# A change to a kernel

A Trainium2 kernel in raw Bass. Each change is traced through the code before it is run; then its result is given, and at the end why.

## The inputs

From the reference program:

~~~python
kernel_name = 'mk_xattn_ffn_d2_seqx_r4_28ab5e'
~~~

The reference program's inputs, by name, type and shape:

~~~text
x: float32 [4, 512, 256]
ctx_1024: float32 [4, 512, 256]
L0_xattn_Wq: float32 [256, 256]
L0_xattn_bq: float32 [256]
L0_xattn_Wk: float32 [256, 256]
L0_xattn_bk: float32 [256]
L0_xattn_Wv: float32 [256, 256]
L0_xattn_bv: float32 [256]
L0_xattn_Er: float32 [512, 16]
L0_ffn_ln1_w: float32 [256]
L0_ffn_ln1_b: float32 [256]
L0_ffn_ln2_w: float32 [256]
L0_ffn_ln2_b: float32 [256]
L0_ffn_Wqkv: float32 [256, 768]
L0_ffn_bqkv: float32 [768]
L0_ffn_Wo: float32 [256, 256]
L0_ffn_bo: float32 [256]
L0_ffn_gate_W: float32 [256, 8]
L0_ffn_fc1_w: float32 [8, 1024, 256]
L0_ffn_fc1_b: float32 [8, 1024]
L0_ffn_fc2_w: float32 [8, 256, 1024]
L0_ffn_fc2_b: float32 [8, 256]
L1_xattn_Wq: float32 [256, 16, 64]
L1_xattn_bq: float32 [16, 64]
L1_xattn_Wk: float32 [256, 16, 64]
L1_xattn_bk: float32 [16, 64]
L1_xattn_Wv: float32 [256, 16, 64]
L1_xattn_bv: float32 [16, 64]
L1_xattn_Wo: float32 [16, 64, 256]
L1_xattn_bo: float32 [256]
L1_ffn_router_w: float32 [16, 256]
L1_ffn_router_b: float32 [16]
L1_ffn_expert_w: float32 [16, 256, 256]
~~~

## The kernel

This version passes the check below. Parts that the changes do not touch are left out, as marked.

~~~python
from contextlib import ExitStack
import concourse.bass as bass
from concourse import mybir
ALU = mybir.AluOpType
ACT = mybir.ActivationFunctionType
AX = mybir.AxisListType
F32 = mybir.dt.float32
F32R = mybir.dt.float32r
BF16 = mybir.dt.bfloat16
I32 = mybir.dt.int32
P = 128
D = 256
DK = D // P
B, S = 4, 512
T = B * S
TB = T // P
RT = S // P
H0, DH0 = 16, 16
HG = P // DH0
HH = H0 // HG
IT = P // HG
VW0 = DH0 + 1
# ... lines 23 to 26 left out
HP = H1 // 2
# ... lines 28 to 34 left out
NT0 = TOP0 * T // P + E0
NTAB = TB + E0 * E0 + NT0 + E0
# ... lines 37 to 42 left out
NG = len(GROUPS)
LAST_UNIT = [max(i for i, (hh, r, _, _) in enumerate(ALL_UNITS) if (hh, r) == g) for g in GROUPS]
PV_AT = [[] for _ in range(NUA + 3)]
for _g in range(NG):
    _first = LAST_UNIT[_g] + 3
    _n = max(LAST_UNIT[_g + 1] - LAST_UNIT[_g] - 1, 2) if _g + 1 < NG else 1
    for _h in range(HG):
        PV_AT[_first + _h * _n // HG].append((_g, _h))
PV_DONE = [max(n for n, at in enumerate(PV_AT) if (g, HG - 1) in at) for g in range(NG)]
Q_AT, SPREAD_AT, QLO_AT, SEL_AT = 0, (1, 3, 5, 7), 8, (9, 11, 12, 14, 15, 17, 18, 20)
HQ = 4
HGS = H0 // HQ
NJ = B * HGS
NSU = RT * HQ
AHEAD = 4
Q_STEP, OT_STEP, MX_STEP = 4, 8, 13
M_USES = [("q", 0), ("q", 1), ("mx", 0)]
for _n in range(NJ + 1):
    M_USES += [("q", _n + 2)] * (_n + 2 < NJ) + [("ot", _n - 1)] * (_n >= 1) + [("mx", _n + 1)] * (_n + 1 < NJ)
# ... lines 62 to 69 stand in the diff
def build(nc, A, out):
    with ExitStack() as ctx:
        sem = lambda name: ctx.enter_context(nc.semaphore(name))
        base = nc.sbuf_base + 31 & ~31
        at = [base]
        def region(nbytes):
            o = at[0]
            at[0] += nbytes + 31 & ~31
            assert at[0] <= nc.sbuf_usable_end, at[0]
            return o
        def place(name, shape, dt, o=None):
            n = 1
            for s in shape[1:]:
                n *= s
            nbytes = n * (2 if dt == BF16 else 4)
            return nc.alloc_sbuf_tensor_at(name, shape, dt, offset=region(nbytes) if o is None else o)
        KB = 1024
        X = place("X", [P, TB, D], F32)
# ... lines 88 to 91 left out
        rVE = region(TB * H0 * VW0 * 4)
# ... lines 93 to 99 left out
        VE = place("VE", [P, TB, H0, VW0], F32, rVE)
        RB = place("RB", [P, HH, S // 8, 8, HG], F32, rR1)
# ... lines 102 to 104 left out
        QB = place("QB", [P, HH, S, HG], F32, rQB)
# ... lines 106 to 108 left out
        WFq = place("WFq", [P, DK, HGS * P], F32, rWF)
        WFk = place("WFk", [P, DK, HGS * P], F32, rWF + 4 * KB)
        WFv = place("WFv", [P, DK, D], F32, rQS)
        WO = place("WO", [P, DK, D], F32, rQS + 2 * KB)
        KP = place("KP", [P, HGS, T], F32, rQB)
        QP = [place(f"QP{i}", [P, S], F32, rKT + 2 * KB * i) for i in range(3)]
        MX = [place(f"MX{i}", [P, RT, P], F32, rKT + 6 * KB + 2 * KB * i) for i in range(2)]
        OS = [place(f"OS{i}", [P, S], F32, rKT + 10 * KB + 2 * KB * i) for i in range(2)]
        maskw = place("maskw", [P, S], F32, rKT + 14 * KB)
        PTf = [place(f"PTf{i}", [P, HQ, S], F32, rPT + 8 * KB * i) for i in range(3)]
# ... lines 119 to 121 left out
        sel = place("sel", [P, HG, P], F32R, rQS + 4 * KB)
        sel_f = place("sel_f", [P, HG, P], F32, rQB)
# ... lines 124 to 134 left out
        B1t = place("B1t", [P, NT0, FK], F32, rPT + 32 * KB)
# ... lines 136 to 138 left out
        pick = place("pick", [P, NT0, E0], F32, rWF + 2 * KB)
        prod = place("prod", [P, NT0, E0], F32, rWF + 4 * KB)
# ... lines 141 to 146 left out
        te_f = place("te_f", [P, NT0], F32)
        te = place("te", [P, NT0], I32)
# ... lines 149 to 152 left out
        K1hi = place("K1hi", [P, HP, S], F32R, rQB)
        K1lo = place("K1lo", [P, HP, S], F32R, rWF)
# ... lines 155 to 157 left out
        QBlo = [place(f"QBlo{i}", [P, S, 2], F32R, rKT + 8 * KB + 4 * KB * i) for i in range(2)]
        q1hi = place("q1hi", [P, S], F32R, rPT + 24 * KB)
        q1lo = place("q1lo", [P, S], F32R, rPT + 26 * KB)
        PT1 = [place(f"PTb{i}", [P, RT, 2 * P], F32, rPT + 8 * KB + 4 * KB * i) for i in range(2)]
        O1T = [place(f"O1T{i}", [P, 8, P], F32, rPT + 16 * KB + 4 * KB * i) for i in range(2)]
        rows1 = place("rows1", [P, H1 * DH1 + D], F32, rW0)
        WE = place("WE", [P, DK, E1, D], F32, rQB)
        NThi = place("NThi", [P, DK, T], F32R, rR1)
        NTlo = place("NTlo", [P, DK, T], F32R, rR1 + 16 * KB)
        WEhi = [place(f"WEhi{i}", [P, DK, 2 * D], F32R, rPT + 4 * KB * i) for i in range(2)]
        WElo = [place(f"WElo{i}", [P, DK, 2 * D], F32R, rPT + 8 * KB + 4 * KB * i) for i in range(2)]
        RW = place("RW", [P, DK, E1], F32)
        GW = place("GW", [P, DK, E0], F32)
        fc2b = place("fc2b", [E0, D], F32)
        rb_row = place("rb_row", [P, E1], F32)
        idf = place("idf", [P, P], F32)
        idb = place("idb", [P, P], BF16)
        maskb = place("maskb", [P, 8, P], BF16)
# ... lines 176 to 181 stand in the diff
        sd = place("sd", [P, TB], F32)
        rstd = place("rstd", [P, TB], F32)
        nm = place("nm", [P, 16], F32)
        rec = place("rec", [P, 8], F32)
        rec16 = place("rec16", [P, RT * HQ], F32)
        tmp = place("tmp", [P, P], F32)
        eps_c = place("eps_c", [P, 1], F32)
        lg = place("lg", [P, TB, E1 + 8], F32)
        lg2 = place("lg2", [P, TB, E1 + 8], F32)
        top = place("top", [P, TB, 8], F32)
        gat = place("gat", [P, TB, E1], F32)
        gA = place("gA", [P, TB], F32)
        gB = place("gB", [P, TB], F32)
        gC = place("gC", [P, TB], F32)
        gT = place("gT", [E0, TB, P], F32, rQS)
        PS = [ctx.enter_context(nc.psum_tensor(f"PS{i}", [P, 512], F32)) for i in range(8)]
        SC, TR, OB, G = PS[0:3], PS[3:5], PS[5], PS[6:8]
        NAT, STB, OUT, MB = PS[0:3], PS[3:6], PS[6], PS[7]
        HQ8 = P // HQ
        xs = nc.dram_tensor("pair_tokens", (NT0 * P, D), F32, kind="Internal").ap()
        ys = nc.dram_tensor("pair_outputs", (NT0 * P, D), F32, kind="Internal").ap()
        ld = {k: sem("ld_" + k) for k in
# ... lines 204 to 209 stand in the diff
        chain = sem("dve_chain")
        s_out = sem("s_out")
        KV1 = HP + 2 * RT
        PER1 = HP + KV1 + 3 * RT
        USE, N_USE = {}, {}
        n_use = 0
        for name, n in [("kv0", 24), ("ln0", TB), ("q0", B * 2 * (1 + HG)), ("ln1", TB), ("kvf", 2 * NJ),
                        ("ont", TB), ("wo", TB), ("ln2", TB), ("rt0", 1), ("rank", 1), ("gt", 4), ("kv1", KV1), ("ln3", TB),
                        ("p1", B * PER1 - KV1), ("ln4", TB), ("rt1", 1)]:
            USE[name], N_USE[name] = n_use, n
            n_use += n
        def slot(name, j, b=0, per=0):
            u = USE[name] + j
            return u % 2, u // 2 + b * (per // 2)
        def kv1_use(b):
            return ("kv1", 0, 0, 0) if isinstance(b, int) and b == 0 else ("p1", HP, b - 1, PER1)
        def wo1_at(final):
            return HP if final else HP + KV1
# ... lines 228 to 249 left out
        ln_sem = {t: {k: sem(f"ln{t}_{k}") for k in ("var", "sd", "nrm")} for t in range(5)}
        ln_sem["h"] = {k: sem(f"lnh_{k}") for k in ("var", "sd", "nrm")}
# ... lines 252 to 272 left out
        f_mr = sem("f_bank_read")
# ... lines 274 to 288 left out
        s_xz = sem("pair_tokens_zeroed")
# ... lines 290 to 303 left out
            SUMS += [(tb, 0), (tb - 1, 1)]
        SUMS += [(TB - 1, 1)]
        block = ctx.enter_context(nc.Block())
        @block.sync
        def _(sp):
            sp.dma_start(CT0[:], A["ctxT"].rearrange("(k p) t -> p k t", p=P)).then_inc(ld["ctx0"], 16)
            for i, w in enumerate(("wq0T", "wk0T", "wv0T")):
                sp.dma_start(W0[:, i], A[w].rearrange("(k p) n -> p k n", p=P)).then_inc(ld["w0"], 16)
            for dst, src in ((cols[:], A["cols"]), (idf[:], A["ident"]), (hm4[:], A["hm4"]), (hm8[:], A["hm8"]),
                             (sel_f[:], A["sel"]), (mask_f[:], A["maskc"])):
                sp.dma_start(dst, src).then_inc(ld["const"], 16)
            for i, r in enumerate(("bv0", "bvf", "bof")):
                sp.dma_start(rows0[:, i], A[r].partition_broadcast(P)).then_inc(ld["const"], 16)
            sp.dma_start(X[:], A["x"].rearrange("(t p) d -> p t d", p=P)).then_inc(ld["x"], 16)
            sp.wait_ge(s_er0, 1)
            for g in range(HG):
                sp.dma_start(ErS[DH0 * g:DH0 * g + DH0, g:g + S], A["ErT"]).then_inc(ld["er"], 16)
            sp.wait_ge(s_zero, 1)
# ... lines 322 to 329 stand in the diff
            sp.dma_start(rb_row[:], A["rb"].partition_broadcast(P)).then_inc(ld["late"], 16)
            sp.dma_start(B1[:], A["fc1b"]).then_inc(ld["late"], 16)
            def expert_weights(e):
                sp.dma_start(EW[:, e, 0:DK * F0].rearrange("p (k f) -> p k f", k=DK),
                             A["fc1T"][e].rearrange("(k p) f -> p k f", p=P)).then_inc(ld["ew"], 16)
# ... lines 335 to 343 stand in the diff
            sp.wait_ge(f_pv, NJ * RT)
            for e in (6, 7):
                expert_weights(e)
            sp.wait_ge(f_mr, M_AT["ot", NJ - 1] + 1)
            expert_weights(2)
            wait_all_stored(sp, "ont")
            expert_weights(4)
            wait_all_stored(sp, "wo")
            sp.dma_start(rconst[:], A["rconst"]).then_inc(ld["route"], 16)
            sp.dma_start(rtab[:], A["rtab"]).then_inc(ld["route"], 16)
            sp.wait_ge(s_xh, TB)
            sp.wait_ge(ln_sem[2]["nrm"], TB)
            expert_weights(3)
            wait_stored(sp, "rt0", 0)
            expert_weights(5)
            def load_tokens(j, s):
                sp.dma_start(xin[s][:], xs[bass.ds(j * P, P), :]).then_inc(s_xin[s], 16)
            def store_outputs(j, s):
# ... lines 362 to 374 left out
            with sp.Fori(1, NT0 // 2 - 1) as jp:
                for s in range(2):
                    moe0_tile(2 * jp + s, s)
            moe0_tile(NT0 - 2, 0, last=True)
            moe0_tile(NT0 - 1, 1, last=True)
            store_outputs(NT0 - 1, 1)
            def context(b):
                sp.dma_start(CTb[:], A["ctxT"].rearrange("(k p) t -> p k t", p=P)[:, :, bass.ds(b * S, S)])\
                    .then_inc(ld["ctx1"], 16)
            context(0)
            for i, w, name in ((1, "wk1", "w1kv"), (2, "wv1", "w1kv"), (0, "wq1", "w1")):
                sp.dma_start(W1[:, i], A[w].rearrange("(k p) n -> p k n", p=P)).then_inc(ld[name], 16)
            sp.wait_ge(s_yst[0], 16 * (NT0 // 2))
            sp.wait_ge(s_yst[1], 16 * (NT0 // 2))
            sp.dma_start(rows1[:, 0:H1 * DH1], A["bv1"].partition_broadcast(P)).then_inc(ld["rows1"], 16)
            sp.dma_start(rows1[:, H1 * DH1:], A["bo1"].partition_broadcast(P)).then_inc(ld["rows1"], 16)
            sp.dma_start(WO1[:], A["wo1"].rearrange("(k p) n -> p k n", p=P)).then_inc(ld["w1"], 16)
            wait_all_written(sp, "kv1", 0)
            context(1)
            with sp.Fori(1, B - 1) as b:
                wait_all_written(sp, "p1", HP, b - 1, PER1)
                context(b + 1)
            i, k = slot("p1", B * PER1 - KV1 - 1)
            sp.wait_ge(g_full[i], k + 1)
            for name, e0, e1 in (("we0", 0, 2), ("we", 2, E1)):
                for k in range(DK):
                    sp.dma_start(WE[:, k, e0:e1], A["we"][e0:e1, k * P:k * P + P, :].rearrange("e p n -> p e n"))\
                        .then_inc(ld[name], 16)
            sp.wait_ge(s_m1, TB * E1 + 2 * TB)
            for i in range(4):
                sp.dma_start(out.rearrange("(t p) d -> p t d", p=P)[:, 4 * i:4 * i + 4], X[:, 4 * i:4 * i + 4])\
                    .then_inc(s_out, 16)
            sp.wait_ge(s_out, 64)
        @block.gpsimd
        def _(pool):
# ... lines 410 to 416 stand in the diff
            for k in range(NJ * RT):
                pool.wait_ge(f_ex, HQ * (k + 1))
                diag = PTf[k % 3][:, :, 0:P]
                nc.gpsimd.affine_select(diag, diag, [[0, HQ], [1, P]], ALU.is_ge, 0.0, base=0, channel_multiplier=-1)\
                    .then_inc(f_ca, 1)
            for tb in range(TB):
                wait_stored(pool, "wo", tb)
                nc.gpsimd.tensor_tensor(X[:, tb], X[:, tb], Hs[:, tb], ALU.add).then_inc(s_xh, 1)
            pool.wait_ge(s_xz, 16 * (NT0 // 8))
            pool.wait_ge(s_e["idx"], 2)
            for tb in range(TB):
                for i in range(TOP0):
                    pool.indirect_dma_start(xs, bass.IndirectOffsetOnAxis(pos[i][:, tb:tb + 1], 0), NM[:, tb, :],
                                            None).then_inc(s_xs, 16)
            for s in range(2):
                pool.wait_ge(s_yst[s], 16 * (NT0 // 2))
            for tb in range(TB):
                for i in range(TOP0):
# ... lines 435 to 438 left out
            for tb in range(TB):
                pool.wait_ge(ln_sem[3]["nrm"], tb + 1)
# ... lines 441 to 447 left out
        def _(pe):
# ... lines 449 to 463 left out
            def ln_transposes(t, name, src):
                for tb in range(TB):
                    bank = bank_for_write(pe, name, tb)
                    pe.wait_ge(ln_sem[t]["nrm"], tb + 1)
# ... lines 468 to 470 left out
            def queries0(name, hh, b, w):
                per, j = HH * (1 + HG if name == "q0" else 1), hh * (1 + HG if name == "q0" else 1)
                bank = bank_for_write(pe, name, j, b, per)
                wrote(project(bank, lambda k: w(k, hh), lambda k: NT[:, k, bass.ds(b * S, S)], S), name, j)
            def repeat0(hh, b, h):
                per, j = HH * (1 + HG), hh * (1 + HG) + 1 + h
# ... lines 477 to 491 left out
            def attention0(a, b, rel, last):
                def scores(n):
                    hh, r, t0, tiles = ALL_UNITS[n]
                    if n % NU == 0:
                        if rel:
                            wait_stored(pe, "q0", hh * (1 + HG) + HG, b, HH * (1 + HG))
                            wait_stored(pe, "q0", hh * (1 + HG) + HG - 1, b, HH * (1 + HG))
# ... lines 499 to 526 left out
                def values(g, h):
# ... lines 528 to 532 left out
                    for c in range(r + 1):
                        lhsT = PT[r % 2][:, c].rearrange("p s (i h) -> p (s i) h", h=HG)[:, :, h]
                        rhs = VE[:, bass.ds(b * RT + c, 1), hh * HG + h, :]
                        ins = mm(OB[:, h * VW0:h * VW0 + VW0], lhsT, rhs,
                                 start=(c == 0), stop=(c == r), skip_group_check=True)
                    if h == HG - 1:
# ... lines 539 to 542 left out
                        scores(n)
                    if 2 <= n < NUA + 2:
                        transposes(n - 2)
                    for g, h in PV_AT[n]:
                        values(g, h)
            WQ0 = lambda k, hh: W0[:, 0, k, hh * P:hh * P + P]
            pe.wait_ge(ld["ctx0"], 16)
            pe.wait_ge(ld["w0"], 48)
            keys_values("kv0", lambda k, hh: W0[:, 1, k, hh * P:hh * P + P], lambda k: W0[:, 2, k, :],
                        lambda k, b: CT0[:, k, b * S:b * S + S], lambda k, tb: CT0[:, k, tb * P:tb * P + P])
            pe.wait_ge(ld["const"], 16 * 9)
            ln_transposes(0, "ln0", lambda tb: nrm[:, tb % 4])
            pe.wait_ge(ld["er"], 16 * HG)
            pe.wait_ge(s_init, 5)
            queries0("q0", 0, 0, WQ0)
            for h in range(HG):
                repeat0(0, 0, h)
            with pe.Fori(0, B - 1) as b:
# ... lines 561 to 568 stand in the diff
                bank = bank_for_write(pe, "kvf", n)
                wrote(project(bank, lambda k: WFk[:, k, g * P:g * P + P],
                              lambda k: NT[:, k, b * S:b * S + S], S), "kvf", n)
            for tb in range(TB):
                bank = bank_for_write(pe, "kvf", NJ + tb)
                wrote(project(bank, lambda k: NT[:, k, tb * P:tb * P + P], lambda k: WFv[:, k, :], D), "kvf", NJ + tb)
            wait_all_stored(pe, "kvf")
            def scores_f(g):
                n, u = divmod(g, NSU)
                r, j = u // HQ, (u + 2) % HQ
                if u == 0:
                    pe.wait_ge(f_mr, M_AT["q", n] + 1)
                if g >= 3:
                    pe.wait_ge(f_max, g - 2)
                b, hg = divmod(n, HGS)
                w, o = P * (r + 1), HQ8 * j
                mm(NAT[g % 3][:, 0:w], QP[n % 3][o:o + DH0, r * P:r * P + P],
                   KP[o:o + DH0, hg, b * S:b * S + w], start=True, stop=True).then_inc(f_nat, 1)
            def scores_t(s):
                n, u = divmod(s, NSU)
                c, j = divmod(u, HQ)
                if u == 0:
                    pe.wait_ge(f_mr, M_AT["mx", n] + 1)
                if s >= 3:
                    pe.wait_ge(f_ex, s - 2)
                b, hg = divmod(n, HGS)
                o = HQ8 * j
                mm(STB[s % 3][:, 0:S - c * P], KP[o:o + DH0 + 1, hg, b * S + c * P:b * S + c * P + P],
                   QP[n % 3][o:o + DH0 + 1, c * P:S], start=True, stop=True).then_inc(f_st, 1)
            def values_f(n, c):
# ... lines 599 to 601 left out
                b, hg = divmod(n, HGS)
                for j in range(HQ):
                    last = mm(OUT[HQ8 * j:HQ8 * j + VW0, c * P:S], VE[:, b * RT + c, hg * HQ + j, :],
# ... lines 605 to 607 left out
            def queries_f(n):
                m = M_AT["q", n]
                b, hg = divmod(n, HGS)
                if m:
                    pe.wait_ge(f_mr, m)
                project(MB, lambda k: WFq[:, k, hg * P:hg * P + P], lambda k: NT[:, k, b * S:b * S + S], S)\
                    .then_inc(f_mw, 1)
            def max_to_rows(n):
                pe.wait_ge(f_mr, M_AT["mx", n])
                pe.wait_ge(f_max, n * NSU + NSU)
                for r in range(RT):
                    last = nc.tensor.transpose(MB[:, r * P:r * P + P], MX[n % 2][:, r, :], idf[:])
                last.then_inc(f_mw, 1)
            def out_to_tokens(n):
                pe.wait_ge(f_mr, M_AT["ot", n])
                pe.wait_ge(f_os, n + 1)
                for r in range(RT):
                    last = nc.tensor.transpose(MB[:, r * P:r * P + P], OS[n % 2][:, r * P:r * P + P], idf[:])
# ... lines 626 to 632 left out
            for n in range(NJ + 1):
                for u in range(NSU):
# ... lines 635 to 641 left out
                    if n < NJ and u in (7, 11, 15):
                        values_f(n, u // HQ - 1)
# ... lines 644 to 649 left out
            for tb in range(TB):
                bank = bank_for_write(pe, "ont", tb)
                pe.wait_ge(f_mr, M_AT["ot", NJ - 1] + 1)
# ... lines 653 to 655 left out
            for tb in range(TB):
                bank = bank_for_write(pe, "wo", tb)
                wait_stored(pe, "ont", tb)
                wrote(project(bank, lambda k: NT[:, k, tb * P:tb * P + P], lambda k: WO[:, k, :], D), "wo", tb)
# ... lines 660 to 732 left out
            with pe.Fori(1, NT0 // 2 - 1) as jp:
                for s in range(2):
                    moe0_tile(2 * jp + s, s, 16 * jp + 16 + 16 * s)
            moe0_tile(NT0 - 2, 0, 16 * (NT0 // 2))
            moe0_tile(NT0 - 1, 1, 0, last=True)
            e_last = expert_of(NT0 - 1)
            pe.wait_ge(s_e["ys"], NT0 - 1)
            down(NT0 - 1, e_last)
            def keys_values1(b):
                name, at, turn, per = kv1_use(b)
                pe.wait_ge(ld["ctx1"], b * 16 + 16)
                for m in range(HP):
                    bank = bank_for_write(pe, name, at + m, turn, per)
                    wrote(project(bank, lambda k: W1[:, 1, k, m * P:m * P + P],
                                  lambda k: CTb[:, k, :], S), name, at + m)
                for r in range(RT):
                    for hf in range(2):
                        j = at + HP + 2 * r + hf
# ... lines 751 to 758 left out
            def attention1(b, final=False):
# ... lines 760 to 763 left out
                def scores(n):
# ... lines 765 to 769 left out
                    for k, (q, keys) in enumerate(((QBhi, K1hi), (QBhi, K1lo), (QBlo, K1hi))):
# ... lines 771 to 792 left out
                for i in range(2):
                    if isinstance(b, int) and not b:
                        wait_stored(pe, "kv1", KV1 - 1 - i)
                    else:
                        wait_stored(pe, "p1", HP + KV1 - 1 - i, b - 1, PER1)
# ... lines 798 to 837 left out
            with pe.Fori(0, E1 // 4) as eq:
                for i in range(2):
                    pe.wait_ge(s_ws, eq * 2 + i + 1)
                    for tb in range(TB):
# ... lines 842 to 846 left out
                        for n, (x, w) in enumerate(parts):
# ... lines 848 to 852 left out
        def _(act):
            af = nc.scalar.activation
            def ln_part(t, name, w=None, bcol=None, transposed=True, split=False):
                act.wait_ge(ln_sem[t]["var"], 1)
                af(sd[:], mv[:, :, 1], ACT.Sqrt, bias=eps_c[:, 0:1]).then_inc(ln_sem[t]["sd"], 1)
                for tb in range(TB if transposed else 0):
                    bank = bank_for_read(act, name, tb)
                    if split:
                        af(NThi[:, :, tb * P:tb * P + P], bank[:, 0:D].rearrange("p (k q) -> p k q", k=DK), ACT.Copy)
                    for k in range(DK):
                        if w is None:
                            last = af(NT[:, k, tb * P:tb * P + P], bank[:, k * P:k * P + P], ACT.Identity)
                        else:
                            last = af(NT[:, k, tb * P:tb * P + P], bank[:, k * P:k * P + P], ACT.Identity,
                                      scale=cols[:, w + k:w + k + 1], bias=cols[:, bcol + k:bcol + k + 1])
                    has_read(last, name, tb)
            def keys(name, bcol):
                for hh in range(HH):
                    for b in range(B):
                        bank = bank_for_read(act, name, hh * B + b)
                        ins = af(KT[:, hh, b * S:b * S + S], bank[:], ACT.Identity,
                                 bias=cols[:, bcol + hh:bcol + hh + 1])
                        has_read(ins, name, hh * B + b)
            def high_parts(hh, b):
                per, j = HH * (1 + HG), hh * (1 + HG)
                bank = bank_for_read(act, "q0", j, b, per)
                wait_stored(act, "q0", j - 1, b, per)
                af(qhi[:], bank[:], ACT.Identity, bias=cols[:, COLS["bq0"] + hh:COLS["bq0"] + hh + 1])\
                    .then_inc(s_qhi, 1)
            def attention0(a, b, rel, last):
                for n in range(NUA + 2):
                    if n < NUA:
# ... lines 885 to 893 left out
                        for i in range(tiles):
                            c = n % 4 * 4 + i
                            ins = af(Pb[:, n % 4, i * w:i * w + w], SC[n % 3][:, i * w:i * w + w], ACT.Exp,
                                     bias=nm[:, c:c + 1])
                        ins.then_inc(a.ex, 1)
                    if n >= 2:
                        m = n - 2
                        hh, r, t0, tiles = ALL_UNITS[m]
                        g = GROUPS.index((hh, r))
                        act.wait_ge(a.tr, b * NUA + m + 1)
                        if t0 == 0 and g >= 2:
                            act.wait_ge(a.pv, b * NG + g - 1)
                        af(PT[r % 2][:, 0:r + 1, t0:t0 + tiles, :].rearrange("p c t q -> p c (t q)"),
                           TR[m % 2][:, 0:(r + 1) * tiles * P].rearrange("p (c q) -> p c q", c=r + 1),
                           ACT.Copy).then_inc(a.pt, 1)
            act.wait_ge(ld["const"], 16 * 9)
            keys("kv0", COLS["bk0"])
            act.wait_ge(s_eps, 1)
            ln_part(0, "ln0")
            high_parts(0, 0)
            with act.Fori(0, B - 1) as b:
                attention0(at0, b, True, False)
            attention0(at0, B - 1, True, True)
            ln_part("h", None, transposed=False)
            ln_part(1, "ln1", COLS["ln1w"], COLS["ln1b"])
            for n in range(NJ):
# ... lines 920 to 932 stand in the diff
                k = n * RT + c
                act.wait_ge(f_st, s + 1)
                if j == 0 and k >= 3:
                    act.wait_ge(f_pv, k - 2)
                w = S - c * P
                af(PTf[k % 3][:, j, 0:w], STB[s % 3][:, 0:w], ACT.Exp, scale=DH0 ** -0.5).then_inc(f_ex, 1)
            def copy_out(n):
                act.wait_ge(f_pv, n * RT + RT)
                if n >= 2:
                    act.wait_ge(f_mw, M_AT["ot", n - 2] + 1)
                af(OS[n % 2][:], OUT[:], ACT.Copy).then_inc(f_os, 1)
            wait_all_stored(act, "kvf")
            queries_f(0)
            queries_f(1)
            for n in range(NJ + 1):
                for u in range(NSU):
                    if n < NJ:
                        exp_f(n * NSU + u)
# ... lines 951 to 954 left out
            for tb in range(TB):
                bank = bank_for_read(act, "ont", tb)
                has_read(af(NT[:, :, tb * P:tb * P + P], bank[:, 0:D].rearrange("p (k q) -> p k q", k=DK),
                            ACT.Copy), "ont", tb)
            ln_part(2, "ln2", COLS["ln2w"], COLS["ln2b"])
            act.wait_ge(s_rt["in0"], 1)
            af(lg2[:, :, 0:E0], lg2[:, :, 0:E0], ACT.Exp).then_inc(s_rt["exp0"], 1)
            for i in range(4):
                bank = bank_for_read(act, "gt", i)
                has_read(af(gT[:, i * 4:i * 4 + 4, :], bank[0:E0, :].rearrange("p (q c) -> p q c", q=4), ACT.Copy),
                         "gt", i)
            def tokens(j):
                act.wait_ge(s_e["xt"], j + 1)
                for k in range(DK):
                    w, bcol = COLS["ln2w"] + k, COLS["ln2b"] + k
                    last = af(xT[:, k, :], PS[0][:, k * P:k * P + P], ACT.Identity, scale=cols[:, w:w + 1],
                              bias=cols[:, bcol:bcol + 1])
                last.then_inc(s_e["xT"], 1)
            def moe0_tile(j, s, last=False):
# ... lines 974 to 976 left out
                for f in range(FK):
                    if f % 4 == 0:
                        act.wait_ge(s_e["tr"], 2 * j + 1 + f // 4)
                    ins = af(hT[:, f, :], PS[3 + f // 4][:, f % 4 * P:f % 4 * P + P], ACT.Gelu,
                             bias=b1c[s][:, f:f + 1])
# ... lines 982 to 985 left out
            with act.Fori(1, NT0 // 2 - 1) as jp:
                for s in range(2):
                    moe0_tile(2 * jp + s, s)
            moe0_tile(NT0 - 2, 0)
            moe0_tile(NT0 - 1, 1, last=True)
            def keys1(b):
                name, at, turn, per = kv1_use(b)
                for m in range(HP):
                    bank = bank_for_read(act, name, at + m, turn, per)
                    af(K1hi[:, m, :], bank[:], ACT.Identity,
                       bias=cols[:, COLS["bk1"] + m:COLS["bk1"] + m + 1]).then_inc(s_khi, 1)
            keys1(0)
            ln_part(3, "ln3")
            def attention1(b, final=False):
                for n in range(64 + 2):
                    if n < 64:
# ... lines 1002 to 1004 left out
                        af(Pb[:, n % 4, :], SC[n % 3][:], ACT.Exp, bias=nm[:, n % 4 * 4:n % 4 * 4 + 1])\
                            .then_inc(at1.ex, 1)
                    if n >= 2:
# ... lines 1008 to 1012 left out
                        af(PT1[g % 2][:, :, (m % 2) * P:(m % 2) * P + P], TR[m % 2][:].rearrange("p (c q) -> p c q", c=RT),
# ... lines 1014 to 1016 left out
                for r in range(RT):
                    for hf in range(2):
                        j = wo1_at(final) + 3 * r + hf
                        bank = bank_for_read(act, "p1", j, b, PER1)
                        has_read(af(O1T[r % 2][:, hf * 4:hf * 4 + 4, :], bank[:].rearrange("p (k q) -> p k q", k=4),
# ... lines 1022 to 1028 left out
            af(lg2[:, :, 0:E1], lg2[:, :, 0:E1], ACT.Exp).then_inc(s_rt["exp1"], 1)
        @block.vector
        def _(dve):
# ... lines 1032 to 1037 left out
            def ln_part(t, name, src, dst, ready=None, first=0):
# ... lines 1039 to 1045 left out
                last.then_inc(ln_sem[t]["var"], 1)
                dve.wait_ge(ln_sem[t]["sd"], 1)
                link(v.reciprocal(rstd[:], sd[:]))
                for tb in range(TB):
# ... lines 1050 to 1052 left out
                    v.tensor_scalar(dst(tb), src(tb), mv[:, tb, 0:1], rstd[:, tb:tb + 1], ALU.subtract, ALU.mult)\
                        .then_inc(ln_sem[t]["nrm"], 1)
            def values(name, row, at):
                for tb in range(TB):
                    bank = bank_for_read(dve, name, at + tb)
                    has_read(v.tensor_tensor(VE[:, tb, :, 0:DH0], bank[:, 0:D].rearrange("p (h d) -> p h d", d=DH0),
                                             rows0[:, row].rearrange("p (h d) -> p h d", d=DH0), ALU.add),
                             name, at + tb)
            def spread(out, bank, bcol, mask):
                n, m = out.shape[1], out.shape[2]
                return v.scalar_tensor_tensor(out, bank.unsqueeze(2).to_broadcast([P, n, m]),
                                              cols[:, bcol:bcol + 1], mask[:].unsqueeze(1).to_broadcast([P, n, m]),
                                              ALU.add, ALU.mult)
            def spread0(name, bcol, hh, b, part, parts):
                per, j = HH * (1 + HG if name == "q0" else 1), hh * (1 + HG if name == "q0" else 1)
# ... lines 1068 to 1074 left out
            def low_parts(hh, b):
                per, j = HH * (1 + HG), hh * (1 + HG)
                bank = bank_for_read(dve, "q0", j, b, per)
                bq = COLS["bq0"] + hh
                has_read(v.scalar_tensor_tensor(qlo[:], bank[:], cols[:, bq:bq + 1], qhi[:].bitcast(F32),
                                                ALU.add, ALU.subtract), "q0", j)
            def spread_repeated(hh, b, h):
                per, j = HH * (1 + HG), hh * (1 + HG) + 1 + h
# ... lines 1083 to 1085 left out
            def prepare0(rel, b, n, last):
# ... lines 1087 to 1090 left out
                if n in SPREAD_AT:
                    spread0("q0" if rel else "qf", COLS["bq0" if rel else "bqkv"], nh, nb, SPREAD_AT.index(n),
# ... lines 1093 to 1104 left out
            def normalised(a, dst, heads, width, g, b, per):
# ... lines 1106 to 1108 left out
                o = OB[:, 0:heads * width].rearrange("p (h w) -> p h w", w=width)
                v.reciprocal(rec[:, 0:heads], o[:, :, width - 1]).then_inc(a.rc, 1)
                dve.wait_ge(a.rc, b * per + g + 1)
                v.tensor_tensor(dst.rearrange("p (h w) -> p h w", w=width - 1), o[:, :, 0:width - 1],
                                rec[:, 0:heads].unsqueeze(2).to_broadcast([P, heads, width - 1]), ALU.mult)\
                    .then_inc(a.mu, 1)
            def attention0(a, b, to_x, last):
                def output(g):
                    hh, r = GROUPS[g]
                    off = (b * RT + r) * D + hh * P
                    if to_x:
                        if g:
                            dve.wait_ge(a.o, b * NG + g)
                        normalised(a, tmp[:], HG, VW0, g, b, NG)
# ... lines 1123 to 1125 left out
                    else:
                        normalised(a, ON[:].rearrange("p t d -> p (t d)")[:, bass.ds(off, P)], HG, VW0, g, b, NG)
# ... lines 1128 to 1137 left out
            v.memset(VE[:, :, :, DH0:VW0], 1.0).then_inc(s_init, 1)
# ... lines 1139 to 1142 left out
            v.tensor_copy(sel[:], sel_f[:]).then_inc(s_init, 1)
            values("kv0", 0, 8)
            dve.wait_ge(ld["x"], 16)
            dve.wait_ge(s_init, 5)
            ln_part(0, "ln0", lambda tb: X[:, tb], lambda tb: nrm[:, tb % 4])
            spread0("q0", COLS["bq0"], 0, 0, 0, 1)
            low_parts(0, 0)
            for h in range(HG):
                spread_repeated(0, 0, h)
            with dve.Fori(0, B - 1) as b:
                attention0(at0, b, True, False)
            attention0(at0, B - 1, True, True)
            dve.wait_ge(at0.o, NG * B)
            ln_part("h", None, lambda tb: X[:, tb], lambda tb: Hs[:, tb])
            dve.wait_ge(ln_sem["h"]["nrm"], TB)
            ln_part(1, "ln1", lambda tb: Hs[:, tb], lambda tb: nrm[:, tb % 4])
            values("kvf", 1, NJ)
            for i in range(2):
# ... lines 1161 to 1167 stand in the diff
                w = P * (r + 1)
                if u == 0 and n >= 2:
                    dve.wait_ge(f_mw, M_AT["mx", n - 2] + 1)
                dve.wait_ge(f_nat, g + 1)
                if g >= 2:
                    dve.wait_ge(f_max, g - 1)
                v.tensor_tensor_reduce(dump[g % 2][:, 0:w], NAT[g % 3][:, 0:w], maskw[:, S - w:S], 1.0, LOW, ALU.add, ALU.max,
                                       MX[n % 2][:, r, HQ8 * j + DH0:HQ8 * j + DH0 + 1]).then_inc(f_max, 1)
            def queries_with_max(n):
                dve.wait_ge(f_mw, M_AT["mx", n] + 1)
                v.tensor_tensor(QP[n % 3][:], MB[:], QP[n % 3][:], ALU.add).then_inc(f_mr, 1)
            def outputs_f(n):
                b, hg = divmod(n, HGS)
                dve.wait_ge(f_mw, M_AT["ot", n] + 1)
                o = MB[:].rearrange("p (r j w) -> p r j w", r=RT, w=HQ8)
                rc = rec16[:].rearrange("p (r j) -> p r j", r=RT)
                v.reciprocal(rc, o[:, :, :, DH0]).then_inc(f_rc, 1)
                dve.wait_ge(f_rc, n + 1)
                on = ON[:, b * RT:b * RT + RT, hg * HQ * DH0:(hg + 1) * HQ * DH0].rearrange("p r (j d) -> p r j d", d=DH0)
                v.tensor_tensor(on, o[:, :, :, 0:DH0], rc.unsqueeze(3).to_broadcast([P, RT, HQ, DH0]), ALU.mult)\
                    .then_inc(f_mr, 1)
# ... lines 1189 to 1200 left out
            for tb in range(TB):
                bank = bank_for_read(dve, "wo", tb)
                dve.wait_ge(s_hb, tb + 1)
                has_read(v.tensor_tensor(Hs[:, tb], bank[:, 0:D], Hs[:, tb], ALU.add), "wo", tb)
            ln_part(2, None, lambda tb: Hs[:, tb], lambda tb: NM[:, tb],
                    ready=lambda tb: wait_stored(dve, "wo", tb))
# ... lines 1207 to 1215 left out
            def over(col, width):
                return col.unsqueeze(2).to_broadcast([P, TB, width])
# ... lines 1218 to 1261 left out
            each = jtab.unsqueeze(2).to_broadcast([P, NT0, E0])
            link(v.tensor_tensor(pick[:], ends[:].unsqueeze(1).to_broadcast([P, NT0, E0]), each, ALU.is_le))
# ... lines 1264 to 1266 left out
            link(v.tensor_tensor(pick[:], te_f[:].unsqueeze(2).to_broadcast([P, NT0, E0]),
                                 etab.unsqueeze(1).to_broadcast([P, NT0, E0]), ALU.is_equal))
            dve.wait_ge(ld["late"], 80)
            for f in range(FK):
                link(v.tensor_tensor(prod[:], pick[:], B1[:, f, :].unsqueeze(1).to_broadcast([P, NT0, E0]), ALU.mult))
# ... lines 1272 to 1298 left out
            with dve.Fori(2, NT0 // 2) as jp:
                for s in range(2):
                    moe0_tile(2 * jp + s, s, 16 * jp - 16 + 16 * s)
            outputs(NT0 - 1, 1, 16 * (NT0 // 2) - 16)
            def keys_values1(b):
                name, at, turn, per = kv1_use(b)
                for m in range(HP):
                    bank = bank_for_read(dve, name, at + m, turn, per)
                    dve.wait_ge(s_khi, b * HP + m + 1)
                    has_read(v.scalar_tensor_tensor(K1lo[:, m, :], bank[:], cols[:, COLS["bk1"] + m:COLS["bk1"] + m + 1],
                                                    K1hi[:].bitcast(F32)[:, m, :], ALU.add, ALU.subtract),
                             name, at + m)
                for r in range(RT):
                    for hf in range(2):
                        j = at + HP + 2 * r + hf
# ... lines 1314 to 1327 left out
            def attention1(b, final=False):
                def queries(p, step):
                    bank = bank_for_read(dve, "p1", p, b, PER1)
                    bias = cols[:, COLS["bq1"] + p:COLS["bq1"] + p + 1]
                    if step == 0:
                        if p:
                            wait_stored(dve, "p1", p - 1, b, PER1)
                        v.tensor_scalar(q1hi[:], bank[:], bias, None, ALU.add).then_inc(s_q1, 1)
                        return
                    dve.wait_ge(s_q1, b * (2 * HP) + 2 * p + (1 if step == 1 else 2))
                    if step == 1:
                        v.scalar_tensor_tensor(q1lo[:], bank[:], bias, q1hi[:].bitcast(F32), ALU.add, ALU.subtract)\
# ... lines 1340 to 1343 left out
                    at = step % 2 * n
                    ins = v.tensor_tensor(out[:, at:at + n, :],
                                          part[:].bitcast(F32)[:, at:at + n].unsqueeze(2).to_broadcast([P, n, 2]),
# ... lines 1347 to 1416 left out
                        dve.wait_ge(s_m1, eq * (4 * TB) + (i + 1) * (2 * TB))
                    else:
                        dve.wait_ge(s_m1, eq * (4 * TB) + (i + 1) * (2 * TB) + SUMS.index((tb, 0)) + 1)
                    v.scalar_tensor_tensor(X[:, tb], PS[tb % 8][:, o * D:o * D + D],
                                           gat_flat[:, bass.ds(4 * eq + 2 * i + tb * E1 + o, 1)], X[:, tb],
                                           ALU.mult, ALU.add).then_inc(s_m1, 1)
                    if (tb, o) == (2, 0) and not last:
                        split_weights(eq * 2 + i + 1, 1 - i)
            dve.wait_ge(ld["we"], 16 * DK)
            with dve.Fori(0, E1 // 4 - 1) as eq:
                for i in range(2):
                    turn(eq, i)
            turn(E1 // 4 - 1, 0)
            turn(E1 // 4 - 1, 1, last=True)
def kernel(**inputs):
    import numpy as np
    import concourse.bacc as bacc
    from concourse.bass_utils import run_bass_kernel_spmd
# ... lines 1435 to 1450 stand in the diff
    for s in range(8):
        masks[:, s] = np.where(p[None, :] > IT * s + (p // HG)[:, None], f(-1e30), f(0))
    selm = np.zeros((P, HG, P), f)
    for h in range(HG):
        selm[:, h] = (p[:, None] // DH0 == h) & (p[:, None] % DH0 == p[None, :] % DH0)
    arrays = {
        "x": x["x"].reshape(T, D), "ctxT": x["ctx_1024"].reshape(T, D).T,
        "wq0T": x["L0_xattn_Wq"].T, "wk0T": x["L0_xattn_Wk"].T, "wv0T": x["L0_xattn_Wv"].T,
        "ErT": x["L0_xattn_Er"].T, "bv0": x["L0_xattn_bv"], "bvf": x["L0_ffn_bqkv"][2 * D:], "bof": x["L0_ffn_bo"],
        "cols": packed, "ident": np.eye(P, dtype=f),
# ... lines 1461 to 1469 stand in the diff
        "rtab": np.tile(np.concatenate([P * np.arange(TB), np.tri(E0).reshape(-1), np.arange(NT0), np.arange(E0)])
                        .astype(f), (P, 1)), "fc2b": x["L0_ffn_fc2_b"],
        "wq1": x["L1_xattn_Wq"].reshape(D, H1 * DH1), "wk1": x["L1_xattn_Wk"].reshape(D, H1 * DH1),
        "wv1": x["L1_xattn_Wv"].reshape(D, H1 * DH1), "wo1": x["L1_xattn_Wo"].reshape(H1 * DH1, D),
        "bv1": x["L1_xattn_bv"].reshape(-1), "bo1": x["L1_xattn_bo"],
        "rwT": x["L1_ffn_router_w"].T, "rb": x["L1_ffn_router_b"], "we": x["L1_ffn_expert_w"],
    }
    nc = bacc.Bacc("TRN2", target_bir_lowering=False, num_devices=1)
    given, A = {}, {}
    for name, a in arrays.items():
        a = np.ascontiguousarray(a)
        given[f"in_{name}"] = a
        A[name] = nc.dram_tensor(f"in_{name}", a.shape, mybir.dt.from_np(a.dtype), kind="ExternalInput").ap()
    out = nc.dram_tensor("out_0", (T, D), F32, kind="ExternalOutput").ap()
    build(nc, A, out)
    r = run_bass_kernel_spmd(nc, [given], core_ids=[0])
    return r.results[0]["out_0"].reshape(B, S, D)
~~~

## The check

Each version is built for the chip and then run in the instruction-level simulator with its race detector on. The run must end, and the outputs must be finite and agree with the reference within bounds. A version can fail by a data race, a semaphore race, a deadlock, NaN or inf, wrong values, a read of memory that it has not written, or a refusal by the build. The simulator fills memory that was never written with NaN and refuses most reads of bytes that still belong to an earlier tile.

## Change 1, to the kernel above

~~~diff
--- before.py
+++ after.py
@@ -62,8 +62,8 @@
 M_AT = {use: i for i, use in enumerate(M_USES)}
 COLS = {}
 _at = 0
-for _name, _n in [("bq0", 2), ("bk0", 2), ("ln1w", 2), ("ln1b", 2), ("ln2w", 2), ("ln2b", 2), ("bqf", HGS),
-                  ("bkf", HGS), ("bq1", HP), ("bk1", HP)]:
+for _name, _n in [("bq0", 2), ("bk0", 2), ("ln1w", 2), ("ln1b", 2), ("ln2w", 2), ("ln2b", 2), ("bqkv", 6),
+                  ("bq1", HP), ("bk1", HP)]:
     COLS[_name] = _at
     _at += _n
 NCOLS = _at
@@ -176,6 +176,7 @@
         hm4 = place("hm4", [P, HG], F32)
         hm8 = place("hm8", [P, 2], F32)
         cols = place("cols", [P, NCOLS], F32)
+        bqk = place("bqk", [P, 2, HGS], F32)
         rows0 = place("rows0", [P, 3, D], F32)
         st = place("st", [P, TB, 6], F32)
         mv = place("mv", [P, TB, 2], F32)
@@ -204,6 +205,8 @@
               ("ctx0", "w0", "const", "x", "er", "wf", "wvo", "late", "route", "ew", "w1kv", "w1", "ctx1", "rows1", "we0", "we")}
         s_er0 = sem("s_er0")
         s_init = sem("s_init")
+        s_bqk = sem("qk_bias_cleared")
+        s_causal = sem("causal_rows")
         s_eps = sem("s_eps")
         g_full = [sem(f"g_full{i}") for i in range(2)]
         g_free = [sem(f"g_free{i}") for i in range(2)]
@@ -322,8 +325,20 @@
             for i in range(NT0 // 8):
                 sp.dma_start(xs.rearrange("(t p) d -> p t d", p=P)[:, 8 * i:8 * i + 8], zero[:]).then_inc(s_xz, 16)
             sp.wait_ge(s_xz, 16 * (NT0 // 8))
-            sp.dma_start(WFk[:], A["wkf"].rearrange("(k p) n -> p k n", p=P)).then_inc(ld["wf"], 16)
-            sp.dma_start(WFq[:], A["wqf"].rearrange("(k p) n -> p k n", p=P)).then_inc(ld["wf"], 16)
+            for i, wf in enumerate((WFq, WFk)):
+                for k in range(DK):
+                    sp.dma_start(wf[:, k].rearrange("p (h w) -> p h w", w=HQ8)[:, :, 0:DH0],
+                                 A["wqkv"][k * P:k * P + P, i * D:i * D + D].rearrange("p (h d) -> p h d", d=DH0))\
+                        .then_inc(ld["wf"], 16)
+            sp.wait_ge(s_bqk, 2)
+            for i in range(2):
+                c = COLS["bqkv"] + 2 * i
+                for g in range(HGS):
+                    for j in range(HQ):
+                        at = (HQ * g + j) % HG * DH0
+                        sp.dma_start(bqk[HQ8 * j:HQ8 * j + DH0, i, g:g + 1],
+                                     A["cols"][at:at + DH0, c + g // 2:c + g // 2 + 1],
+                                     allow_slow_non_contiguous=True).then_inc(ld["wf"], 16)
             sp.dma_start(GW[:], A["gate_w"].rearrange("(k p) n -> p k n", p=P)).then_inc(ld["late"], 16)
             sp.dma_start(RW[:], A["rwT"].rearrange("(k p) n -> p k n", p=P)).then_inc(ld["late"], 16)
             sp.dma_start(fc2b[:], A["fc2b"]).then_inc(ld["late"], 16)
@@ -335,9 +350,8 @@
                 sp.dma_start(EW[:, e, DK * F0:].rearrange("p (k d) -> p k d", k=FK),
                              A["fc2T"][e].rearrange("(k p) d -> p k d", p=P)).then_inc(ld["ew"], 16)
             sp.wait_ge(ln_sem["h"]["var"], 1)
-            sp.dma_start(WFv[:], A["wvf"].rearrange("(k p) n -> p k n", p=P)).then_inc(ld["wvo"], 16)
+            sp.dma_start(WFv[:], A["wqkv"][:, 2 * D:].rearrange("(k p) n -> p k n", p=P)).then_inc(ld["wvo"], 16)
             sp.dma_start(WO[:], A["wo"].rearrange("(k p) n -> p k n", p=P)).then_inc(ld["wvo"], 16)
-            sp.dma_start(maskw[:], A["maskw"]).then_inc(ld["wvo"], 16)
             sp.wait_ge(f_st, NJ * NSU)
             for e in (0, 1):
                 expert_weights(e)
@@ -410,7 +424,14 @@
             nc.gpsimd.memset(ErS[:], 0.0).then_inc(s_er0, 1)
             nc.gpsimd.memset(eps_c[:], LN_EPS).then_inc(s_eps, 1)
             nc.gpsimd.memset(zero[:], 0.0).then_inc(s_zero, 1)
+            nc.gpsimd.memset(bqk[:, 0], 0.0).then_inc(s_bqk, 1)
+            nc.gpsimd.memset(bqk[:, 1], -1.0).then_inc(s_bqk, 1)
             pool.wait_ge(ld["const"], 16 * 9)
+            pool.wait_ge(ln_sem["h"]["var"], 1)
+            nc.gpsimd.memset(maskw[:], 0.0).then_inc(s_causal, 1)
+            pool.wait_ge(s_causal, 1)
+            nc.gpsimd.affine_select(maskw[:, S - P:], maskw[:, S - P:], [[-1, P]], ALU.is_ge, -1e30, base=0,
+                                    channel_multiplier=1).then_inc(s_causal, 1)
             for tb in range(TB):
                 pool.wait_ge(ln_sem[1]["nrm"], tb + 1)
                 nc.gpsimd.tensor_tensor(Hs[:, tb], Hs[:, tb], rows0[:, 2], ALU.add).then_inc(s_hb, 1)
@@ -561,8 +582,8 @@
                 attention0(at0, b, True, False)
             attention0(at0, B - 1, True, True)
             ln_transposes(1, "ln1", lambda tb: nrm[:, tb % 4])
-            pe.wait_ge(ld["wf"], 32)
-            pe.wait_ge(ld["wvo"], 48)
+            pe.wait_ge(ld["wf"], 16 * (2 * DK + 2 * HGS * HQ))
+            pe.wait_ge(ld["wvo"], 32)
             wait_all_stored(pe, "ln1")
             for n in range(NJ):
                 b, g = divmod(n, HGS)
@@ -920,13 +941,12 @@
                 b, g = divmod(n, HGS)
                 bank = bank_for_read(act, "kvf", n)
                 has_read(af(KP[:, g, b * S:b * S + S], bank[:], ACT.Identity,
-                            bias=cols[:, COLS["bkf"] + g:COLS["bkf"] + g + 1]), "kvf", n)
+                            bias=bqk[:, 1, g:g + 1]), "kvf", n)
             def queries_f(n):
                 act.wait_ge(f_mw, M_AT["q", n] + 1)
                 if n >= 3:
                     act.wait_ge(f_st, (n - 2) * NSU)
-                c = COLS["bqf"] + n % HGS
-                af(QP[n % 3][:], MB[:], ACT.Identity, bias=cols[:, c:c + 1]).then_inc(f_mr, 1)
+                af(QP[n % 3][:], MB[:], ACT.Identity, bias=bqk[:, 0, n % HGS:n % HGS + 1]).then_inc(f_mr, 1)
             def exp_f(s):
                 n, u = divmod(s, NSU)
                 c, j = divmod(u, HQ)
@@ -1161,7 +1181,7 @@
                 last = v.memset(MX[i][:], 0.0)
             last.then_inc(f_mz, 1)
             dve.wait_ge(f_mz, 1)
-            dve.wait_ge(ld["wvo"], 48)
+            dve.wait_ge(s_causal, 2)
             def row_max(g):
                 n, u = divmod(g, NSU)
                 r, j = u // HQ, (u + 2) % HQ
@@ -1435,16 +1455,9 @@
     x = {k: np.asarray(a) for k, a in inputs.items()}
     f = np.float32
     col = lambda a, n: a.reshape(n, P).T
-    def heads(a, extra):
-        a = a.reshape(*a.shape[:-1], H0, DH0)
-        o = np.zeros((*a.shape[:-2], H0, P // HQ), f)
-        o[..., 0:DH0] = a
-        o[..., DH0] = extra
-        return o.reshape(*a.shape[:-2], H0 * P // HQ)
     packed = np.concatenate([
         col(x["L0_xattn_bq"], 2), col(x["L0_xattn_bk"], 2), col(x["L0_ffn_ln1_w"], 2), col(x["L0_ffn_ln1_b"], 2),
-        col(x["L0_ffn_ln2_w"], 2), col(x["L0_ffn_ln2_b"], 2),
-        col(heads(x["L0_ffn_bqkv"][:D], 0.0), HGS), col(heads(x["L0_ffn_bqkv"][D:2 * D], -1.0), HGS),
+        col(x["L0_ffn_ln2_w"], 2), col(x["L0_ffn_ln2_b"], 2), col(x["L0_ffn_bqkv"], 6),
         col(x["L1_xattn_bq"], HP), col(x["L1_xattn_bk"], HP)], axis=1)
     p = np.arange(P)
     masks = np.zeros((P, 8, P), f)
@@ -1461,9 +1474,7 @@
         "hm4": np.where(p[:, None] // DH0 == np.arange(HG)[None, :], f(DH0 ** -0.5), f(0)),
         "hm8": np.where(p[:, None] // DH1 == np.arange(2)[None, :], f(DH1 ** -0.5), f(0)),
         "sel": selm, "maskc": masks,
-        "wqf": heads(x["L0_ffn_Wqkv"][:, :D], 0.0), "wkf": heads(x["L0_ffn_Wqkv"][:, D:2 * D], 0.0),
-        "wvf": x["L0_ffn_Wqkv"][:, 2 * D:], "maskw": np.where(np.arange(S)[None, :] - (S - P) > p[:, None], f(-1e30), f(0)),
-        "wo": x["L0_ffn_Wo"], "gate_w": x["L0_ffn_gate_W"],
+        "wqkv": x["L0_ffn_Wqkv"], "wo": x["L0_ffn_Wo"], "gate_w": x["L0_ffn_gate_W"],
         "fc1T": x["L0_ffn_fc1_w"].transpose(0, 2, 1), "fc2T": x["L0_ffn_fc2_w"].transpose(0, 2, 1),
         "fc1b": x["L0_ffn_fc1_b"].reshape(E0, FK, P).transpose(2, 1, 0),
         "rconst": np.concatenate([p[:, None] < p[None, :], np.ones((P, P), bool)], axis=1).astype(f),
~~~

### Trace

1. The hunks, in order.
- `COLS`: `bqf` and `bkf` (4 columns each) become `bqkv` (6 columns); `NCOLS` shrinks by 2.
- New SBUF tensor `bqk` [128, 2, 4] F32, in its own region.
- New semaphores `s_bqk`, `s_causal`.
- SP: two whole loads of `WFk` and `WFq` become four partial loads from `wqkv`, then a wait on `s_bqk` and 32 small loads into `bqk`, all on `ld["wf"]`.
- SP: `WFv` comes from `wqkv[:, 2*D:]`; the `maskw` load goes.
- Pool: memsets of `bqk`; memset and `affine_select` of `maskw`.
- PE: the `ld["wf"]` wait goes 32 to 576, the `ld["wvo"]` wait 48 to 32.
- ACT: the biases of `KP` and `QP` come from `bqk`.
- DVE: the `ld["wvo"]` wait becomes `s_causal >= 2`.
- Host: `heads()` is removed, along with `wqf`, `wkf`, `wvf` and `maskw`.

2. `COLS`. `packed` now holds 12 + 6 + HP + HP columns, which matches the list. `bqkv` starts at column 12. The one other printed use, `COLS["bq0" if rel else "bqkv"]`, is reached with `rel` True in both printed `attention0` calls, and the key now exists either way.

3. The weight loads. `HGS = 4`, `HQ8 = 32`, `DH0 = 16`. `WFq` and `WFk` are [128, 2, 512] F32, 4 KB each, at `rWF` and `rWF + 4*KB`. `wf[:, k].rearrange("p (h w) -> p h w", w=HQ8)` is [128, 16, 32], and `[:, :, 0:DH0]` cuts it to [128, 16, 16]. The source `wqkv[kP:kP+128, iD:iD+256]` reshapes to [128, 16, 16], so the shapes agree. Head 0 writes columns 0..15, head 7 writes 224..239, head 15 writes 480..495. Columns 16..31 of each group of 32 are not written by these DMAs.

4. What stood in those columns before? `heads(..., 0.0)` built `np.zeros((..., H0, P // HQ))`, filled `0:DH0` and set column `DH0` to 0.0. The old DMA `sp.dma_start(WFk[:], ...)` wrote all 512 columns, zeros included. The diff adds memsets for `bqk` and `maskw` only, and none for `WFq` or `WFk`.

5. Who reads the padding? `project(bank, lambda k: WFk[:, k, g * P:g * P + P], lambda k: NT[...], S)` takes 128 whole columns as the stationary operand. For n = 0 (b = 0, g = 0) these are columns 0..127, of which 16..31, 48..63, 80..95 and 112..127 are unwritten. For n = 7 (g = 3) and n = 15 (g = 3) they are 384..511, with the same gaps. `queries_f` reads `WFq` in the same way.

6. Does anything else write those bytes first? The printed tensors placed in `rWF` are `pick` (+2 KB), `prod` (+4 KB) and `K1lo`, all written in the routing and layer-1 phases, after these reads.
- One candidate is `zero`. The weight loads follow `sp.wait_ge(s_xz, 16 * (NT0 // 8))`, which waits for the stores out of `zero[:]`. That wait would fit `zero` sharing bytes with `WFq` and `WFk`.
- The store copies 8 token tiles of 256 floats, so `zero` is 8 KB per partition, exactly the size of `WFq` plus `WFk`.
- The `place` line of `zero` is left out, so its offset cannot be read.

7. Both cases followed.
- If `zero` lies elsewhere, the padding was never written. The first `kvf` matmul reads unwritten bytes. If that read is let through as NaN, PSUM partitions 16..31 become NaN, `KP` row `o + 16` becomes NaN, and `scores_t` reads `KP[o:o + DH0 + 1]`, so every score is NaN.
- If `zero` lies at `rWF`, the bytes hold 0.0, ordered by memset, `s_zero`, `s_xz`, the loads and `ld["wf"]`. The arithmetic would then be right: row 16 of `KP` is 0 + (-1). But the bytes were last written under the name `zero` and never under `WFq` or `WFk`, and the check refuses most reads of bytes that still belong to an earlier tile.
- In both cases no printed line writes the padding under the name that PE reads.

8. `bqk`. Pool memsets both halves and raises `s_bqk` to 2. SP waits for 2 before its loads, so the partial overwrites are ordered after the memsets. Head h = 4g + j has its bias at element 16h, which is column h // 8 = g // 2 and partition (h % 8) * 16.
- i = 0, g = 0, j = 0: `at` = 0, column 12, into partitions 0..15.
- i = 0, g = 1, j = 2: h = 6, `at` = 96, column 12, into partitions 64..79.
- i = 1, g = 3, j = 3: h = 15, `at` = 112, column 14 + 1 = 15, into partitions 96..111.

All three match `col(bqkv, 6)`. Rows 17..31 of the key bias are now -1 instead of 0, but the scores read only `o:o + DH0` and `o:o + DH0 + 1`, so those rows never enter a product.

9. The `ld["wf"]` count. There are 4 weight loads and 2·4·4 = 32 bias loads, so 36·16 = 576 = `16 * (2*DK + 2*HGS*HQ)`. This is the full total, so no partial count can meet it. ACT reads `bqk` after `bank_for_read(act, "kvf", n)` or `f_mw`, and both follow PE's wait on 576. `s_bqk` is raised at Pool's start with no wait in front of it, so SP does not stall.

10. `ld["wvo"]`. Two loads remain, for a total of 32, and PE waits for 32. DVE no longer waits on it. Its old wait guarded `maskw`, and DVE's reads of `WFv` results go through the `kvf` banks that PE fills after its own wait.

11. `maskw` ordering. It lies at `rKT + 14*KB`, over earlier keys. The old load followed `ln_sem["h"]["var"] >= 1`, and Pool's memset waits on the same value, which DVE raises after `dve.wait_ge(at0.o, NG * B)`. The memset raises `s_causal` to 1, Pool waits for 1, the select raises it to 2, and DVE waits for 2 before `row_max`. The Trainium skill, GPSIMD Engine Reference, warns that consecutive Pool instructions are not a barrier between cores; `pool.wait_ge(s_causal, 1)` supplies that wait. Pool's next loop needs `ln_sem[1]["nrm"]`, which comes later than `"h"`, so no cycle forms.

12. `maskw` values. On columns 384..511 with local column c, the expression is p - c >= 0: keep 0 where c <= p, fill -1e30 where c > p. The host built -1e30 where `col - (S - P) > p`, which is the same set. All 512 columns are written by the memset under the name `maskw`, and the operand is in SBUF, which Pool may access.

13. Weighing. The counts, the bias indices and the mask all close. The open fault is the padding of `WFq` and `WFk`, first read by the matmul of `kvf` n = 0 on every schedule. A pass needs both that `zero` overlays `rWF` and that its bytes may be read under the new names; the size match and the `s_xz` wait make the first plausible, but no printed line shows it. The forecast is that the simulator stops at that first `WFk` read, as a read of bytes never written or still held by an earlier tensor, ahead of any NaN in the scores.

Verdict before the run: it reads memory that it has not written, or goes out of bounds (chance of passing: 40 in 100).

### Result

The version read memory that it had not written, or went out of bounds.

~~~text
RuntimeError: Attempt to read data for sbuf tensor WFk_65 (id: 22) accessed memory that's potentially conflicting with
  - zero_89 (line 85, 
~~~

## Trying a fix

Step 7's second case holds: the message, cut after `line 85, `, names the read tensor `WFk_65` (id 22) and the older owner `zero_89`. The padding must be written as zeros under `WFk` and `WFq`, after `s_xz` and before the partial loads.

~~~diff
--- before.py
+++ after.py
@@ -326,4 +326,5 @@
                 sp.dma_start(xs.rearrange("(t p) d -> p t d", p=P)[:, 8 * i:8 * i + 8], zero[:]).then_inc(s_xz, 16)
             sp.wait_ge(s_xz, 16 * (NT0 // 8))
+            sp.wait_ge(s_bqk, 4)
             for i, wf in enumerate((WFq, WFk)):
                 for k in range(DK):
@@ -331,5 +332,4 @@
                                  A["wqkv"][k * P:k * P + P, i * D:i * D + D].rearrange("p (h d) -> p h d", d=DH0))\
                         .then_inc(ld["wf"], 16)
-            sp.wait_ge(s_bqk, 2)
             for i in range(2):
                 c = COLS["bqkv"] + 2 * i
@@ -427,4 +427,7 @@
             nc.gpsimd.memset(bqk[:, 0], 0.0).then_inc(s_bqk, 1)
             nc.gpsimd.memset(bqk[:, 1], -1.0).then_inc(s_bqk, 1)
+            pool.wait_ge(s_xz, 16 * (NT0 // 8))
+            nc.gpsimd.memset(WFq[:], 0.0).then_inc(s_bqk, 1)
+            nc.gpsimd.memset(WFk[:], 0.0).then_inc(s_bqk, 1)
             pool.wait_ge(ld["const"], 16 * 9)
             pool.wait_ge(ln_sem["h"]["var"], 1)
~~~

Pool clears both whole tensors once every store out of `zero` has landed, and SP starts the partial loads only at the full `s_bqk` total of 4, so the padding holds zeros under the right names. SP issues the `s_xz` stores before its new wait, so no cycle forms. The remaining risk is a fault in the bias loads, the mask or a left-out line that the stop at `WFk` hid; the trace found those parts sound. Chance of passing: 87 in 100.

The patched version passed the check.

The run confirms that written padding was all the check lacked. It does not show that the chip would fail without the memsets, and the patched version was not run on a chip. The message shows that `zero` overlaps `WFk`, but not how far, and it says nothing of `WFq`. Where `zero` covers the padding, the memsets write zeros over zeros and the patch only quiets the check. The patch keeps the change whole. It orders slightly more than needed: the `WFq` loads also wait for the memset of `WFk`. The printed lines show no other place to mend.

## Why change 1 failed

The deciding rule is the checker's, stated under The check: most reads of bytes that still belong to an earlier tensor are refused, and the matmul's read of `WFk` is one of them. Before the change, the whole-tensor loads protected these lines, because they also wrote the zeros from `heads(..., 0.0)` into the padding.

Likely only the checker objects. The old memset of `zero` precedes the read through `s_zero`, `s_xz` and `ld["wf"]`, so any padding that `zero` covers would hold 0.0, unless a left-out line writes there in between. The offset of `zero` is not printed, and the chip case is not run.

The trace in hindsight. Steps 3 to 5 and 7 decide the case and hold. Step 7 showed that either placement of `zero` ends in a failure, so the verdict did not depend on the left-out line.

The result settles the doubt of steps 6 and 13: `zero` does overlap `WFk`, so the premise of step 7's first case, that `zero` lies elsewhere, is false. Whether `zero` covers all the padding stays open. Step 6 rested on the left-out `place` line of `zero` and said so. Step 11's "over earlier keys" rested on the left-out placement of `KT`. Step 2's claim that `rel` is True rested on the left-out call of `prepare0`: the printed `attention0` calls on DVE pass True for `to_x`.

The bias indices, the 576 count and the mask lines of steps 8 to 12 stand unchanged in the patched version, which passed. The `s_bqk` wait of step 8 is now for 4 and comes before the weight loads. Step 9's remark that nothing stands in front of `s_bqk` now holds for its first two increments only.

To carry over. When a whole-tensor load of host-padded data becomes a partial load into a tensor placed over shared bytes, compare the columns written with the columns the matmul reads. Under this check, each column that such a matmul reads needs a writer under the tensor's own name, even where an earlier tensor left the right zeros there.
